# A change to a kernel

A Trainium2 kernel in raw Bass. Each change is traced through the code before it is run; then its result is given, and at the end why.

## The inputs

The reference program's inputs, by name, type and shape:

~~~text
dense_ctx: float32 [1024, 16]
ids: int32 [1024, 39]
tbl_0: float32 [1250, 16]
tbl_1: float32 [12500, 16]
tbl_2: float32 [125000, 16]
tbl_3: float32 [1000, 16]
tbl_4: float32 [125000, 16]
tbl_5: float32 [1250, 16]
tbl_6: float32 [125000, 16]
tbl_7: float32 [1250, 16]
tbl_8: float32 [125000, 16]
tbl_9: float32 [1000, 16]
tbl_10: float32 [125000, 16]
tbl_11: float32 [1250, 16]
tbl_12: float32 [125000, 16]
tbl_13: float32 [125000, 16]
tbl_14: float32 [1250, 16]
tbl_15: float32 [1250, 16]
tbl_16: float32 [125000, 16]
tbl_17: float32 [1000, 16]
tbl_18: float32 [125000, 16]
tbl_19: float32 [1000, 16]
tbl_20: float32 [12500, 16]
tbl_21: float32 [1000, 16]
tbl_22: float32 [1000, 16]
tbl_23: float32 [125000, 16]
tbl_24: float32 [1250, 16]
tbl_25: float32 [125000, 16]
tbl_26: float32 [125000, 16]
tbl_27: float32 [12500, 16]
tbl_28: float32 [1250, 16]
tbl_29: float32 [1000, 16]
tbl_30: float32 [1250, 16]
tbl_31: float32 [125000, 16]
tbl_32: float32 [125000, 16]
tbl_33: float32 [1250, 16]
tbl_34: float32 [1250, 16]
tbl_35: float32 [1000, 16]
tbl_36: float32 [12500, 16]
tbl_37: float32 [12500, 16]
tbl_38: float32 [1250, 16]
W_top1: float32 [208, 512]
b_top1: float32 [512]
W_top2: float32 [512, 256]
b_top2: float32 [256]
W_top3: float32 [256, 1]
L0_rec_W0: float32 [1521, 128]
L0_rec_W1: float32 [2496, 128]
~~~

## The kernel

This version passes the check below. Parts that the changes do not touch are left out, as marked.

~~~python
from contextlib import ExitStack
import numpy as np
import concourse.bass as bass
from concourse import mybir
ALU = mybir.AluOpType
ACT = mybir.ActivationFunctionType
AX = mybir.AxisListType
F32 = mybir.dt.float32
F32R = mybir.dt.float32r
BF16 = mybir.dt.bfloat16
I32 = mybir.dt.int32
P = 128
BATCH, FIELDS, DIM, MAPS = 1024, 39, 16, 128
NEXT = MAPS // 2
DENSE, TOP1, TOP2 = 16, 512, 256
BLOCKS = BATCH // P
QUARTERS = 4
TILES = BLOCKS * QUARTERS
DT = DIM // QUARTERS
BANK = 512
COLS = DT * P
PAIR = 2
# ... lines 23 to 26 left out
REST_AT = (0, 32, 64)
ROWS_R = REST_AT[-1] + REST
CH0 = FULL0 + 1
OWN = FULL0 - 1
PART = DIM - DT
# ... lines 32 to 37 stand in the diff
KR = LOW_AT + FPAD
TILE_EVENTS = "FVR0F0FV0HTVWFF"
FIRST_EVENTS = "FFR0F0FF0FKTWFF"
# ... lines 41 to 48 stand in the diff
XSEL = 2
SLOTS = 2
NSPLIT = 9
NLOW = 8
NPROD = 10
FILL_LEAD = 3
MULT_LEAD = 4
ACT_LEAD = 2
# ... lines 57 to 59 left out
LOW_LEAD = 1
# ... lines 61 to 64 left out
STORE_LAG = 3
# ... lines 66 to 69 left out
FIRST_FIELDS = 20
CUTS = 10
HOT_AT = (0, 1, 2, 3, 5)
# ... lines 73 to 84 stand in the diff
    found = []
    for q, events in enumerate(tiles):
        kinds = list(events)
# ... lines 88 to 96 left out
def plan():
    events, done = [], {}
    def add(kind, at):
        if kind in AHEAD and at >= TILES:
            return
        if kind in TOWER and at < 0:
            kind = "-"
        layer = layer_of(kind)
        if kind in "HKR":
# ... lines 106 to 110 left out
    for kind, tile in HEAD_EVENTS:
        add(kind, tile)
    for t in range(TILES):
        kinds = first_block()[t] if t < QUARTERS else block_events()[t % QUARTERS]
        for kind in kinds:
# ... lines 116 to 119 left out
    for kind, b in TAIL_EVENTS:
# ... lines 121 to 126 left out
    found = [[(r, two[c * P + r]) for r in range(P)] for c in range(FULL0)]
# ... lines 128 to 139 left out
def selections():
    sel = np.zeros((KR, CH0, P), np.float32)
# ... lines 142 to 155 left out
def build(nc, ids, tables, places_in, small_in, counts_in, sel_in, fold_in, w0a_in, w0b_in, w1_in, dense_in, top1_in, b1_in, top2_in, b2_in,
          top3_in, eye_in, out):
    events = plan()
    n_ev = len(events)
# ... lines 160 to 176 stand in the diff
    first, last, split_of = {}, {}, {}
# ... lines 178 to 183 stand in the diff
    def opens(e):
        return first[layer_of(events[e][0]), events[e][1]] == e
    def low_closes(tile):
        return split_of[tile] + LAG1 > last["1", tile]
    def closes(e):
        return last[layer_of(events[e][0]), events[e][1]] == e
    def prod(e):
        return (upto["steps1"][e] - 1) % NPROD
    def half(e):
# ... lines 193 to 200 stand in the diff
    with ExitStack() as ctx:
        def sb(name, shape, dt=F32):
            return ctx.enter_context(nc.sbuf_tensor(name, shape, dt))
        def sem(name):
            return ctx.enter_context(nc.semaphore(name))
        ids_now = sb("ids_now", [P, FIELDS], I32)
        ids_all = sb("ids_all", [P, BLOCKS, FIELDS], I32)
        rows = sb("rows", [P, FIELDS * DIM])
        rows_kept = sb("rows_kept", [P, DIM, FPAD])
        xrows = sb("xrows", [FPAD, XRING, COLS])
        xsel = sb("xsel", [KR, XSEL, COLS], F32R)
# ... lines 212 to 215 left out
        w0h = sb("w0h", [P, CH0, MAPS], F32R)
        w0l = sb("w0l", [P, CH0, MAPS], F32R)
        w1 = sb("w1", [P, CH1, MAPS])
        w1x = sb("w1x", [P, 2, MAPS], F32R)
        w1h = sb("w1h", [P, len(split_chunks), PAIR, MAPS], F32R)
        w1l = sb("w1l", [P, len(split_chunks), PAIR, MAPS], F32R)
        sel = sb("sel", [KR, CH0, P], F32R)
        fold = sb("fold", [P, CH0, FIELDS])
        eye = sb("eye", [P, P])
# ... lines 225 to 236 left out
        places = sb("places", [FIRST_FIELDS, P], I32)
        place_i = sb("place_i", [FIRST_FIELDS, P], I32)
        place_b = sb("place_b", [FIRST_FIELDS, P], BF16)
        eye_b = sb("eye_b", [FIRST_FIELDS, FIRST_FIELDS], BF16)
# ... lines 241 to 247 stand in the diff
        small = products[:, 2:6, :].rearrange("p n c -> p (n c)")[:, 0:FIRST_FIELDS * CUTS * DIM]
        hot = products[:, 6:9, :].rearrange("p n c -> p (n c)")[:, 0:FIRST_FIELDS * P]
# ... lines 250 to 256 stand in the diff
        all_loaded = sem("all_loaded")
        places_loaded = sem("places_loaded")
        small_loaded = sem("small_loaded")
        place_ready = sem("place_ready")
        cut_ready = sem("cut_ready")
        placed = sem("placed")
        hot_ready = sem("hot_ready")
        found = sem("found")
        masked_ready = sem("masked_ready")
        kept = sem("kept")
        own_ready = sem("own_ready")
        w_high = sem("w_high")
        w0_loaded = sem("w0_loaded")
# ... lines 270 to 277 stand in the diff
        dense_loaded = sem("dense_loaded")
        folded = sem("folded")
        w_ready = sem("w_ready")
# ... lines 281 to 287 stand in the diff
        rounded = sem("rounded")
        low_v = sem("low_v")
        low_w = sem("low_w")
        low_p = sem("low_p")
        split0_done = sem("split0_done")
# ... lines 293 to 321 left out
        def wait_low(engine, e, i):
            if events[e][0] in "HV":
                engine.wait_ge(low_p, through("low_p", e, i))
            elif events[e][0] in "KW":
                engine.wait_ge(low_w, through("low_w", e, i))
            else:
                engine.wait_ge(low_v, through("low_v", e, i))
        def wait_split(engine, e, i):
            if events[e][0] in LAYER0:
                engine.wait_ge(split0_done, through("splits0", e, i))
            else:
                engine.wait_ge(split1_done, through("splits1", e, i))
        def wait_read(engine, e, i):
            if events[e][0] == "F":
                engine.wait_ge(native_done, through("native", e, i))
            elif events[e][0] in "VW":
                wait_low(engine, e, i)
            else:
                wait_split(engine, e, i)
        def wait_halves(engine, e, i):
# ... lines 342 to 347 stand in the diff
            if e < head:
                return -1, -1, -1
            b, at = min((e - head) // per_block, BLOCKS), e - head
            at -= b * per_block
# ... lines 352 to 367 left out
        def _(sp):
            def spread_x(e, i):
                _, tile, c = events[e]
                was = user_before(e, "steps1", NPROD)
                if was is not None:
# ... lines 373 to 394 stand in the diff
                if kind_of(e - 1) == "M" and events[e - 1][1] + 1 < BLOCKS:
                    sp.wait_ge(filled, through("fills", e - 1, i))
                    load_dense(events[e - 1][1] + 1, i)
            sp.dma_start(ids_now[:], ids[0]).then_inc(ids_loaded, 16)
            sp.dma_start(places[:], places_in).then_inc(places_loaded, 16)
            sp.dma_start(counts[:], counts_in).then_inc(places_loaded, 16)
            sp.dma_start(eye[:], eye_in).then_inc(places_loaded, 16)
            sp.dma_start(small, small_in).then_inc(small_loaded, 16)
            sp.dma_start(stage_w0a, w0a_in).then_inc(w0_loaded, 16)
            sp.dma_start(stage_w0b, w0b_in).then_inc(w0_loaded, 16)
            sp.dma_start(fold[:], fold_in).then_inc(w0_loaded, 16)
            sp.dma_start(stage_sel, sel_in).then_inc(sel_loaded, 16)
            sp.dma_start(w1[:].rearrange("p c m -> p (c m)"), w1_in).then_inc(w1_loaded, 16)
            sp.dma_start(ids_all[:], ids.rearrange("b p f -> p b f")).then_inc(all_loaded, 16)
            sp.dma_start(top1[:], top1_in).then_inc(top_loaded, 16)
            sp.dma_start(top2[:], top2_in).then_inc(top_loaded, 16)
            sp.dma_start(top3[:], top3_in).then_inc(top_loaded, 16)
            sp.dma_start(b1[:], b1_in).then_inc(top_loaded, 16)
            sp.dma_start(b2[:], b2_in).then_inc(top_loaded, 16)
            sp.wait_ge(setup_v, 1)
            load_dense(0, 0)
            timeline(sp, slots_of)
            sp.wait_ge(y_ready, BLOCKS + 1)
            sp.dma_start(out, y_row[:, P:]).then_inc(stored, 16)
            sp.wait_ge(stored, 16)
        @block.gpsimd
        def _(pool):
# ... lines 422 to 428 stand in the diff
                    wait_split(pool, was, i)
                pool.wait_ge(rounded, through("rounds", e, i))
                pool.tensor_tensor(zl[:, lo(e), :], products[:, prod(e), :], zh[:, half(e), :].bitcast(F32),
                                   ALU.subtract).then_inc(low_p, 1)
            def low_last(e, i):
                was = user_before(e, "whole", NLOW)
                if was is not None:
                    wait_split(pool, was, i)
                pool.wait_ge(rounded, through("rounds", e, i))
                pool.tensor_tensor(zl[:, lo(e), 0:COLS], products[:, prod(e), COLS:WIDE],
                                   zh[:, half(e), 0:COLS].bitcast(F32), ALU.subtract).then_inc(low_p, 1)
# ... lines 440 to 446 stand in the diff
                    n, of = late.index(at), len(late) + len(free_slots(1, 0, GATHER_END))
                elif at in early and b + 1 < BLOCKS:
                    n, of = before + early.index(at), before + len(early)
                else:
                    return ()
# ... lines 452 to 460 stand in the diff
                    low1(e + LOWP_LEAD, i)
                if e < head or b >= BLOCKS:
                    return
                for f in gathers_at(b, at):
                    gather(f)
            pool.wait_ge(ids_loaded, 16)
            for f in range(FIRST_FIELDS, FIELDS):
# ... lines 468 to 503 stand in the diff
                    dve.wait_ge(hid_ready, tile + 1 + i * QUARTERS)
                uses = sum(k in LAYER1 and prod(x) == prod(e) for x, (k, _, _) in enumerate(events[:e + 1]))
                dve.wait_ge(spread[prod(e)], 48 * uses + i * (48 * a_block["steps1"] // NPROD))
                to = products[:, prod(e), :].rearrange("p (a b) -> p a b", a=PAIR)
                dve.tensor_tensor(to, to, hid[:, tile % 2:tile % 2 + 1, :].to_broadcast([P, PAIR, COLS]),
                                  ALU.mult).then_inc(multiplied, 1)
            def low0(e, i):
                was = user_before(e, "whole", NLOW)
                if was is not None:
                    wait_split(dve, was, i)
                dve.wait_ge(squared, through("steps0", e, i))
                dve.tensor_tensor(zl[:, lo(e), :], slot_of(e).rearrange("p a b -> p (a b)"),
                                  zh[:, half(e), :].bitcast(F32), ALU.subtract).then_inc(low_v, 1)
            def low_rest(e, i):
                dve.wait_ge(squared, through("steps0", e, i))
                to = zh[REST_AT[2]:ROWS_R, half(e), 0:COLS]
                dve.tensor_tensor(to, slot_of(e)[REST_AT[2]:ROWS_R, 0, :], to.bitcast(F32),
                                  ALU.subtract).then_inc(low_v, 1)
            def low1(e, i):
                was = user_before(e, "whole", NLOW)
# ... lines 524 to 528 left out
            def low_last(e, i):
                was = user_before(e, "whole", NLOW)
# ... lines 531 to 540 left out
            def sum_last(which, feat, lo, b, i, ready, part, feats):
                dve.wait_ge(ready, QUARTERS * (b + 1) + i * QUARTERS)
                dve.wait_ge(part, 2 * (b + 1) + i * 2)
                if b > 0:
                    dve.wait_ge(filled, through("fills", first["M", b - 1], i))
                dve.tensor_reduce(feat[lo:P, :], maps[lo:P, which, PART:].rearrange("p d b -> p b d"), AX.X,
                                  ALU.add).then_inc(feats, 1)
            def sum_rest():
                tile = TILES - 1
                wait_split(dve, split_of[tile], 0)
                dve.wait_ge(native_done, through("native", last["1", tile], 0))
                dve.wait_ge(cur_part, 2 * BLOCKS)
                dve.wait_ge(filled, through("fills", first["M", BLOCKS - 2], 0))
                for d in range(DT):
                    if d > 0:
                        dve.wait_ge(last_sum, d)
                    ins = dve.scalar_tensor_tensor(feat_c[:], acc[tile % 2][:, d * P:(d + 1) * P], 0.0,
                                                   maps[:, 1, PART, :] if d == 0 else feat_c[:], ALU.max, ALU.add)
# ... lines 559 to 565 stand in the diff
                if kind_of(e + LOW_LEAD) == "W":
                    low1(e + LOW_LEAD, i)
                if kind_of(e + MULT_LEAD) in tuple(LAYER1):
# ... lines 569 to 578 stand in the diff
                if (q, at) in DIRECT_PARTS:
                    sum_part(0, NEXT, DIRECT_PARTS.index((q, at)), b, i, direct_ready, direct_part)
                if (q, at) == DIRECT_LAST:
                    sum_last(0, feat_d, NEXT, b, i, direct_ready, direct_part, direct_feats)
# ... lines 583 to 592 left out
            def keep(g):
                lo, hi = g * FOUNDS, min(FIRST_FIELDS, (g + 1) * FOUNDS)
                n = hi - lo
                dve.wait_ge(found, g + 1)
                dve.tensor_tensor(masked[:, g % 2, 0:n * CUTS * DIM].rearrange("p (f d) -> p f d", d=DIM),
                                  psum[:, FOUND_AT[g], 0:n * CUTS * DIM].rearrange("p (f d) -> p f d", d=DIM),
                                  cut_hot[:, lo:hi, :].rearrange("p f c -> p (f c)").unsqueeze(2)
                                  .to_broadcast([P, n * CUTS, DIM]), ALU.mult).then_inc(masked_ready, 1)
                dve.wait_ge(masked_ready, g + 1)
                dve.tensor_reduce(rows_kept[:, :, lo:hi].rearrange("p d f -> p f d"),
# ... lines 603 to 608 stand in the diff
            dve.wait_ge(place_ready, 1)
            dve.tensor_copy(place_b[:], place_i[:]).then_inc(place_ready, 1)
            dve.wait_ge(ids_loaded, 16)
            dve.tensor_scalar(cut_i[:], ids_now[:, 0:FIRST_FIELDS], 7, None,
                              ALU.logical_shift_right).then_inc(cut_ready, 1)
            dve.wait_ge(cut_ready, 1)
            dve.tensor_copy(cut[:], cut_i[:]).then_inc(cut_ready, 1)
            dve.wait_ge(cut_ready, 2)
            dve.tensor_tensor(cut_hot[:], cut[:].unsqueeze(2).to_broadcast([P, FIRST_FIELDS, CUTS]),
                              counts[:, 1:].unsqueeze(1).to_broadcast([P, FIRST_FIELDS, CUTS]),
                              ALU.is_equal).then_inc(cut_ready, 1)
            for n in range(len(HOT_AT)):
                place_hot(n)
# ... lines 622 to 633 stand in the diff
            rest_l = slice(REST_AT[1], REST_AT[1] + REST)
# ... lines 635 to 661 stand in the diff
                wait_halves(act, e, i)
                r, n = (ROWS_R, 1) if events[e][0] == "R" else (P, PAIR)
                src = slot_of(e)[0:r, 0:n, :].rearrange("p a b -> p (a b)")
                act.activation(zh[0:r, half(e), 0:n * COLS], src, ACT.Square).then_inc(high0_ready, 1)
                act.activation(src, src, ACT.Square).then_inc(squared, 1)
            def round_high(e, i):
                act.wait_ge(multiplied, through("steps1", e, i))
                wait_halves(act, e, i)
                act.copy(zh[:, half(e), :], products[:, prod(e), :]).then_inc(rounded, 1)
            def round_last(e, i):
                act.wait_ge(multiplied, through("steps1", e, i))
                wait_halves(act, e, i)
                act.copy(zh[:, half(e), 0:COLS], products[:, prod(e), COLS:WIDE]).then_inc(rounded, 1)
            def relu0(tile, i):
                a = acc[tile % 2]
                wait_split(act, last["0", tile], i)
                if tile >= 2:
                    act.wait_ge(multiplied, through("steps1", last["1", tile - 2], i))
# ... lines 680 to 690 left out
            def copy_y(e, b, i):
                at = (b + 1) * P + i * P
                to = y_row[:, at:at + P] if isinstance(i, int) else y_row[:, bass.ds(at, P)]
                act.copy(to, slot_of(e)[0:1, 1, 0:P]).then_inc(y_ready, 1)
            def tower_pieces(e):
                kind, b, _ = events[e]
# ... lines 697 to 710 left out
            def tower(e, i):
                kind, b, _ = events[e]
# ... lines 713 to 716 left out
                if kind == "M":
                    for m in range(TOP1 // P):
                        ins = act.activation(act1[:, m, :], slot_of(e)[:, 0, m * P:(m + 1) * P], ACT.Relu,
                                             bias=b1[:, m:m + 1])
                    ins.then_inc(top1_act, 1)
                    copy_y(e, b - 1, i)
                if kind == "N":
                    for m in range(TOP2 // P):
                        ins = act.activation(act2[:, m, :], slot_of(e)[:, 0, m * P:(m + 1) * P], ACT.Relu,
                                             bias=b2[:, m:m + 1])
                    ins.then_inc(top2_act, 1)
                if kind == "Y":
                    copy_y(e, b, i)
            def slots_of(e, i):
                for tile in range(TILES):
                    if last["0", tile] + RELU_LAG == e:
                        relu0(tile, i)
                if kind_of(e + TOWER_LEAD) in tuple(TOWER):
# ... lines 735 to 741 stand in the diff
                if kind_of(e + ROUND_LEAD) in ("V", "W"):
                    round_high(e + ROUND_LEAD, i)
                for tile in range(TILES):
                    if last["1", tile] + 1 == e and tile < TILES - 1:
# ... lines 746 to 749 left out
            act.copy(sel[:].rearrange("p s m -> p (s m)"), stage_sel).then_inc(sel_ready, 1)
            act.wait_ge(w1_loaded, 16)
            act.copy(w1x[:, 0, :], w1[:, HALF, :]).then_inc(w_high, 1)
            for n, c in enumerate(split_chunks):
                act.copy(w1h[:, n], w1[:, c:c + PAIR, :]).then_inc(w_high, 1)
            act.wait_ge(folded, 1)
            act.copy(stage_own, acc[0][0:FIELDS, 0:MAPS]).then_inc(own_ready, 1)
            act.wait_ge(own_ready, 1)
            act.copy(w0h[:].rearrange("p c m -> p (c m)"), stage_w0a).then_inc(w_high, 1)
# ... lines 759 to 762 left out
        def _(pe):
            def third_layer(e, b, i):
                pe.wait_ge(top2_act, b + 2 + i)
                for q in range(TOP2 // P):
                    ins = pe.matmul(slot_of(e)[0:1, 1, 0:P], top3[:, q:q + 1], act2[:, q, :],
                                    start=(q == 0), stop=(q == TOP2 // P - 1))
                return ins
            def fill_pieces(e):
                kind, b, _ = events[e]
                if kind == "M":
# ... lines 773 to 777 left out
                    pe.wait_ge(cur_feats, BLOCKS)
# ... lines 779 to 781 left out
                if kind == "N":
                    for q in range(TOP1 // P):
                        pe.wait_ge(last_act1, q + 1)
                        for m in range(TOP2 // P):
                            ins = pe.matmul(slot_of(e)[:, m, 0:P], top2[:, q, m * P:(m + 1) * P], act1[:, q, :],
                                            start=(q == 0), stop=(q == TOP1 // P - 1))
                            if q == TOP1 // P - 1:
                                ins.then_inc(last_top2, 1)
                if kind == "Y":
                    for q in range(TOP2 // P):
                        pe.wait_ge(last_act2, q + 1)
                        ins = pe.matmul(slot_of(e)[0:1, 1, 0:P], top3[:, q:q + 1], act2[:, q, :],
                                        start=(q == 0), stop=(q == TOP2 // P - 1))
# ... lines 795 to 805 stand in the diff
                        pe.wait_ge(y_ready, b + 1 + i)
                    else:
                        pe.wait_ge(top2_act, b + 2 + i)
                to = slot_of(e)
# ... lines 810 to 812 left out
                if kind == "M":
# ... lines 814 to 817 left out
                    for m in range(TOP1 // P):
                        for q, f in enumerate((feat_c, feat_d)):
                            ins = pe.matmul(to[:, 0, m * P:(m + 1) * P], top1[:, q, m * P:(m + 1) * P], f[:],
                                            start=(q == 0), stop=(q == 1))
                    ins.then_inc(filled, 1)
                    return
                if kind == "N":
                    pe.wait_ge(top1_act, tile + 1 + i)
                    for m in range(TOP2 // P):
                        for q in range(TOP1 // P):
                            ins = pe.matmul(to[:, 0, m * P:(m + 1) * P], top2[:, q, m * P:(m + 1) * P], act1[:, q, :],
# ... lines 829 to 848 stand in the diff
                kind, tile, _ = events[e]
                if opens(e) and kind in LAYER0 and tile >= 2:
                    pe.wait_ge(cur_ready, tile - 1 + i * QUARTERS)
                if opens(e) and kind in LAYER1:
                    pe.wait_ge(direct_ready, tile + 1 + i * QUARTERS)
            def native(e, i):
                kind, tile, c = events[e]
                wait_acc(e, i)
                pe.wait_ge(multiplied, through("steps1", e, i))
                chunks = range(PAIR if kind == "F" else 1)
                for n in chunks:
                    ins = pe.matmul(acc[tile % 2], w1[:, c + n, :], products[:, prod(e), n * COLS:(n + 1) * COLS],
                                    start=(opens(e) and n == 0),
                                    stop=(closes(e) and n == chunks[-1] and not low_closes(tile)))
# ... lines 863 to 873 stand in the diff
                for n in range(PAIR):
                    ins = pe.matmul(acc[tile % 2], w0h[:, c + n, :], zl[:, lo(e), n * COLS:(n + 1) * COLS],
                                    start=False, stop=(closes(e) and n == PAIR - 1))
                ins.then_inc(split0_done, 1)
            def rest0(e, i):
                _, tile, c = events[e]
# ... lines 880 to 886 stand in the diff
                pe.matmul(acc[tile % 2], w1x[:, 0, :], zh[:, half(e), 0:COLS], start=False, stop=False)
                pe.matmul(acc[tile % 2], w1x[:, 1, :], zl[:, lo(e), 0:COLS], start=False,
# ... lines 889 to 894 stand in the diff
                        pe.matmul(acc[tile % 2], w[:, split_chunks.index(c), n, :],
                                  zh[:, half(e), n * COLS:(n + 1) * COLS], start=False, stop=False)
            def low1(e, i):
                _, tile, c = events[e]
                wait_low(pe, e, i)
                for n in range(PAIR):
                    ins = pe.matmul(acc[tile % 2], w1h[:, split_chunks.index(c), n, :],
# ... lines 902 to 910 stand in the diff
                if kind_of(e) == "R":
                    rest0(e, i)
                if kind_of(e - LAG1) in ("H", "K"):
# ... lines 914 to 916 left out
                if kind_of(e) in ("F", "H", "K"):
                    native(e, i)
                if kind_of(e) == "0":
                    high0(e, i)
# ... lines 921 to 928 stand in the diff
                ins = pe.matmul(psum[:, HOT_AT[f // HOTS], f % HOTS * P:(f % HOTS + 1) * P],
                                eye_b[:, f:f + 1].to_broadcast([FIRST_FIELDS, P]), place_b[:], start=True, stop=True)
                if f % HOTS == HOTS - 1:
                    ins.then_inc(placed, 1)
            pe.wait_ge(small_loaded, 16)
            width = CUTS * DIM
            for f in range(FIRST_FIELDS):
                pe.wait_ge(hot_ready, f // HOTS + 1)
                ins = pe.matmul(psum[:, FOUND_AT[f // FOUNDS], f % FOUNDS * width:(f % FOUNDS + 1) * width],
                                hot[:, f * P:(f + 1) * P], small[:, f * width:(f + 1) * width], start=True, stop=True)
                if f % FOUNDS == FOUNDS - 1 or f == FIRST_FIELDS - 1:
                    ins.then_inc(found, 1)
            pe.wait_ge(setup_v, 3)
            for c in range(CH0):
                ins = pe.matmul(acc[0][0:FIELDS, 0:MAPS], fold[:, c, :], stage_w0a[:, c * MAPS:(c + 1) * MAPS],
# ... lines 944 to 952 stand in the diff
    import concourse.bacc as bacc
    from concourse.bass_utils import run_bass_kernel_spmd
    nc = bacc.Bacc("TRN2", target_bir_lowering=False, num_devices=1)
    arrays = {}
    def given(name, a):
        a = np.ascontiguousarray(a)
        arrays[name] = a
        return nc.dram_tensor(name, a.shape, mybir.dt.from_np(a.dtype), kind="ExternalInput").ap()
# ... lines 961 to 968 left out
    small = small.reshape(CUTS, P, FIRST_FIELDS, DIM).transpose(1, 2, 0, 3).reshape(P, -1)
    counts = np.concatenate([np.arange(P)[:, None], np.tile(np.arange(CUTS), (P, 1))], axis=1).astype(np.float32)
    ids = np.asarray(inputs["ids"])[:, order].reshape(BLOCKS, P, FIELDS)
    w0 = np.asarray(inputs["L0_rec_W0"]).reshape(FIELDS, FIELDS, MAPS)[order][:, order].reshape(-1, MAPS)
# ... lines 973 to 980 stand in the diff
    top1[:, 0] = t1[NEXT:NEXT + MAPS]
    top1[NEXT:, 1] = t1[0:NEXT]
    top1[0:DENSE, 1] = t1[NEXT + MAPS:]
    args = [
# ... lines 985 to 1001 left out
        nc.dram_tensor("y_dram", (1, BATCH), F32, kind="ExternalOutput").ap(),
# ... lines 1003 to 1006 left out
~~~

## The check

Each version is built for the chip and then run in the instruction-level simulator with its race detector on. The run must end, and the outputs must be finite and agree with the reference within bounds. A version can fail by a data race, a semaphore race, a deadlock, NaN or inf, wrong values, a read of memory that it has not written, or a refusal by the build. The simulator fills memory that was never written with NaN and refuses most reads of bytes that still belong to an earlier tile.

## Change 1, to the kernel above

~~~diff
--- before.py
+++ after.py
@@ -32,6 +32,7 @@
 CH1 = -(-FIELDS // 2)
 FPAD = 2 * CH1
 HALF = CH1 - 1
+TWICE = FPAD - 3
 QUARTER = P // 4
 SPREADS = ((QUARTER, NEXT, 0), (0, QUARTER, 1), (P - QUARTER, QUARTER, 1))
 LOW_AT = 64
@@ -41,8 +42,10 @@
 FIRST_TILES = 2
 TOWER_AT = {1: (12, "M"), 2: (13, "N")}
 AHEAD = {"F": 0, "H": 0, "K": 0, "V": 0, "W": 0, "0": 1, "R": 1, "T": 2}
+TRANSPOSED = "TQ"
 LAYER0, LAYER1, SPLIT1, WHOLE, TOWER = "0R", "FHKVW", "HKVW", "0HKVW", "MNY"
-HEAD_EVENTS = [("T", 0), ("R", 0), ("0", 0), ("0", 0), ("0", 0), ("T", 1)] + [("-", None)] * 3
+HEAD_EVENTS = [("Q", 0), ("0", 0), ("T", 0), ("0", 0), ("R", 0), ("0", 0), ("T", 1)] + [("-", None)] * 3
+HEAD_SLOTS = (0, 1, 0, 2, 1, 0, 1)
 TAIL_EVENTS = [("-", None)] * 6 + [(k, BLOCKS - 1) for k in TOWER]
 RING = 4
 XRING = 2
@@ -73,12 +76,14 @@
 HOTS = FIRST_FIELDS // len(HOT_AT)
 FOUND_AT = (6, 7, 0, 1, 2, 3, 5)
 FOUNDS = -(-FIRST_FIELDS // len(FOUND_AT))
-LAY_OUT_AT = (27, 34)
-GATHER_AT = (30, 54)
+LAY_OUT_AT = {27: (0,), 34: (1, 2)}
+GATHER_AT = {30: 0, 54: 2}
 GATHER_END = 30
-FIELD_PARTS = ((0, FIRST_FIELDS), (FIRST_FIELDS, FIELDS))
-AWAKE = 48
-AWAKE_AT = {-2: 7, 0: 5}
+FIELD_PARTS = ((0, FIRST_FIELDS), (FIRST_FIELDS, 33), (33, FIELDS))
+EARLY = 2
+EARLY_ROWS = 32
+AWAKE = 30
+AWAKE_AT = {-2: 7, 1: 5}
 def layer_of(kind):
     return "1" if kind in LAYER1 else "0" if kind in LAYER0 else kind
 def with_tower(tiles):
@@ -160,17 +165,19 @@
     head = len(HEAD_EVENTS)
     per_block = sum(map(len, block_events()))
     block_at = [head + per_block * b for b in range(BLOCKS)]
-    counted = {"fills": "T" + LAYER0 + TOWER, "slots": "T" + LAYER0 + TOWER, "copies": "T", "steps0": LAYER0,
+    counted = {"fills": TRANSPOSED + LAYER0 + TOWER, "slots": TRANSPOSED + LAYER0 + TOWER, "copies": TRANSPOSED,
+               "selected": TRANSPOSED, "steps0": LAYER0,
                "splits": LAYER0 + SPLIT1, "whole": WHOLE, "splits0": LAYER0, "splits1": SPLIT1, "steps1": LAYER1,
                "native": "FHK", "rounds": SPLIT1, "low_v": "0R", "low_w": "KW", "low_p": "HV"}
     upto = {}
     for name, kinds in counted.items():
         n, upto[name] = 0, []
-        for kind, _, _ in events:
-            n += kind in kinds
+        for kind, tile, _ in events:
+            n += kind in kinds and not (name == "copies" and (kind, tile) == ("T", 0))
             upto[name].append(n)
     a_block = {name: to[block_at[2]] - to[block_at[1]] for name, to in upto.items()}
-    assert not (a_block["slots"] % SLOTS or a_block["splits"] % NSPLIT or a_block["steps1"] % NPROD or a_block["whole"] % NLOW)
+    assert len(FIELD_PARTS) == 3 and not (a_block["slots"] % SLOTS or a_block["splits"] % NSPLIT or a_block["steps1"] % NPROD or a_block["whole"] % NLOW)
+    first_split = next(e for e, event in enumerate(events) if event[0] in "VW")
     split_chunks = sorted({c for kind, _, c in events if kind in "VW"})
     def through(name, e, i):
         return upto[name][e] + i * a_block[name]
@@ -178,6 +185,7 @@
     for e, (kind, tile, c) in enumerate(events):
         layer = layer_of(kind)
         first.setdefault((layer, tile), e)
+        first.setdefault((kind, tile), e)
         last[layer, tile] = e
         if kind in SPLIT1:
             split_of[tile] = e
@@ -193,8 +201,24 @@
         return (upto["splits"][e] - 1) % NSPLIT
     def lo(e):
         return (upto["whole"][e] - 1) % NLOW
+    def slot_no(e):
+        n = upto["slots"][e]
+        return HEAD_SLOTS[n - 1] if n <= len(HEAD_SLOTS) else n % SLOTS
     def slot_of(e):
-        return slot[(upto["slots"][e] - 1) % SLOTS]
+        return slot[slot_no(e)]
+    def slot_user_before(e):
+        users = [x for x in range(e) if events[x][0] in counted["slots"] and slot_no(x) == slot_no(e)]
+        return users[-1] if users else None
+    def xbuf(e):
+        return (upto["selected"][e] - 1) % XSEL
+    def rows_for(e):
+        kind, tile, c = events[e]
+        return first["Q", 0] if tile == 0 and c < EARLY * PAIR else first["T", tile]
+    def last_reader(e):
+        return max(x for x, event in enumerate(events) if event[0] in LAYER0 and event[1] == events[e][1]
+                   and rows_for(x) == e)
+    def stores(tile):
+        return 16 * (tile // RING + 1 + (tile % RING == 0))
     def user_before(e, name, back):
         n = upto[name][e] - back
         return None if n < 1 else upto[name].index(n)
@@ -241,7 +265,7 @@
         cut_i = sb("cut_i", [P, FIRST_FIELDS], I32)
         cut = sb("cut", [P, FIRST_FIELDS])
         cut_hot = sb("cut_hot", [P, FIRST_FIELDS, CUTS])
-        x_dram = nc.dram_tensor("x_dram", (RING, 2, CH1, COLS), F32, kind="Internal").ap()
+        x_dram = nc.dram_tensor("x_dram", (RING, FPAD, COLS), F32, kind="Internal").ap()
         stage_sel = maps[:].rearrange("p a d b -> p (a d b)")[0:KR, 0:CH0 * P]
         stage_w0a = products[:, 1, 0:CH0 * MAPS]
         stage_w0b = products[:, 0, 0:CH0 * MAPS]
@@ -250,7 +274,7 @@
         masked = products[:, 9, :].rearrange("p (a c) -> p a c", a=2)[:, :, 0:FOUNDS * CUTS * DIM]
         stage_own = stage_w0a[0:FIELDS, OWN * MAPS:(OWN + 1) * MAPS]
         psum = ctx.enter_context(nc.psum_tensor("psum", [P, 8, BANK], F32))
-        slot = [psum[:, PAIR * s:PAIR * s + PAIR, :] for s in range(SLOTS)]
+        slot = [psum[:, at:at + PAIR, :] for at in (0, PAIR, 6)]
         acc = [psum[:, 4 + s, :] for s in range(2)]
         hid = psum[:, 6:8, :]
         ids_loaded = sem("ids_loaded")
@@ -270,8 +294,8 @@
         w1_loaded = sem("w1_loaded")
         sel_loaded = sem("sel_loaded")
         top_loaded = sem("top_loaded")
-        gathered = [sem(f"gathered{n}") for n in range(2)]
-        laid_out = [sem(f"laid_out{n}") for n in range(2)]
+        gathered = [sem(f"gathered{n}") for n in range(3)]
+        laid_out = [sem(f"laid_out{n}") for n in range(3)]
         setup_v = sem("setup_v")
         spread = [sem(f"spread{n}") for n in range(NPROD)]
         x_stored = [sem(f"x_stored{n}") for n in range(RING)]
@@ -281,7 +305,10 @@
         sel_ready = sem("sel_ready")
         filled = sem("filled")
         copied = sem("copied")
+        x_ready = sem("x_ready")
         x_split = sem("x_split")
+        late_rows = sem("late_rows")
+        w1_low = sem("w1_low")
         high0_ready = sem("high0_ready")
         squared = sem("squared")
         multiplied = sem("multiplied")
@@ -342,6 +369,8 @@
             was = user_before(e, "splits", NSPLIT)
             if was is not None:
                 wait_split(engine, was, i)
+        def part_of(f):
+            return next(n for n, (lo, hi) in enumerate(FIELD_PARTS) if lo <= f < hi)
         def kind_of(e):
             return events[e][0] if 0 <= e < n_ev else None
         def tile_slot(e):
@@ -373,22 +402,30 @@
                     wait_read(sp, was, i)
                 if opens(e) and tile == 0:
                     sp.wait_ge(x_stored[0], 16)
+                if tile == 0 and 2 * (c + PAIR) > EARLY_ROWS:
+                    sp.wait_ge(x_stored[0], stores(0))
                 for at, n, h in SPREADS:
                     if at == P - QUARTER and closes(e) and tile + 1 < TILES:
-                        sp.wait_ge(x_stored[(tile + 1) % RING], 16 * ((tile + 1) // RING + 1) + i * 16)
-                    src = x_dram[tile % RING, h, c:c + PAIR, :]
+                        sp.wait_ge(x_stored[(tile + 1) % RING], stores(tile + 1) + i * 16)
+                    src = x_dram[tile % RING, 2 * c + PAIR * h:2 * c + PAIR * h + PAIR, :]
                     sp.dma_start(products[at:at + n, prod(e), :].rearrange("p (n c) -> p n c", n=PAIR),
                                  src.partition_broadcast(n)).then_inc(spread[prod(e)], 16)
             def store_x(e, i):
-                tile = events[e][1]
-                sp.wait_ge(copied, through("copies", e, i))
-                sp.dma_start(x_dram[tile % RING].rearrange("h n c -> (h n) c"),
-                             xrows[:, tile % XRING, :]).then_inc(x_stored[tile % RING], 16)
+                kind, tile, _ = events[e]
+                lo, hi = (0, EARLY_ROWS) if kind == "Q" else (EARLY_ROWS if tile == 0 else 0, FPAD)
+                if (kind, tile) == ("T", 0):
+                    sp.wait_ge(late_rows, 1)
+                else:
+                    sp.wait_ge(copied, through("copies", e, i))
+                sp.dma_start(x_dram[tile % RING, lo:hi, :],
+                             xrows[lo:hi, tile % XRING, :]).then_inc(x_stored[tile % RING], 16)
             def load_dense(b, i):
                 src = dense_in[b] if isinstance(i, int) else dense_in[bass.ds(b + i, 1)].rearrange("a d n -> (a d) n")
                 sp.dma_start(feat_d[0:DENSE, :], src).then_inc(dense_loaded, 16)
             def slots_of(e, i):
-                if kind_of(e - STORE_LAG) == "T":
+                if e - 2 * STORE_LAG == first["T", 0]:
+                    store_x(first["T", 0], i)
+                if kind_of(e - STORE_LAG) in tuple(TRANSPOSED) and e - STORE_LAG != first["T", 0]:
                     store_x(e - STORE_LAG, i)
                 if kind_of(e + SPREAD_LEAD) in tuple(LAYER1):
                     spread_x(e + SPREAD_LEAD, i)
@@ -422,7 +459,7 @@
             def gather(f):
                 pool.indirect_dma_start(rows[:, f * DIM:(f + 1) * DIM], None, tables[f],
                                         bass.IndirectOffsetOnAxis(ap=ids_now[:, f:f + 1],
-                                                                  axis=0)).then_inc(gathered[f >= FIRST_FIELDS], 16)
+                                                                  axis=0)).then_inc(gathered[part_of(f)], 16)
             def low1(e, i):
                 was = user_before(e, "whole", NLOW)
                 if was is not None:
@@ -440,7 +477,7 @@
             def free_slots(b, lo, hi):
                 return [at for at in range(lo, hi) if kind_of(block_at[b] + at + LOWP_LEAD) not in ("H", "V")]
             def gathers_at(b, at):
-                late = free_slots(1, GATHER_AT[0], per_block)
+                late = free_slots(1, min(GATHER_AT), per_block)
                 early = free_slots(min(b, 1), 0, GATHER_END)
                 before = 0 if b == 0 else len(late)
                 if at in late and b + 2 < BLOCKS:
@@ -452,9 +489,8 @@
                 return range(FIELDS * n // of, FIELDS * (n + 1) // of)
             def slots_of(e, i):
                 b, at = place_of(e)
-                for part in range(2):
-                    if e >= head and at == GATHER_AT[part] and b + 2 < BLOCKS:
-                        pool.wait_ge(laid_out[part], b + 2 + i)
+                if e >= head and at in GATHER_AT and b + 2 < BLOCKS:
+                    pool.wait_ge(laid_out[GATHER_AT[at]], b + 2 + i)
                 if kind_of(e + LOWP_LEAD) == "H":
                     low_last(e + LOWP_LEAD, i)
                 if kind_of(e + LOWP_LEAD) == "V":
@@ -468,36 +504,48 @@
                 gather(f)
             pool.wait_ge(laid_out[0], 1)
             pool.wait_ge(laid_out[1], 1)
+            pool.wait_ge(laid_out[2], 1)
+            for n, c in enumerate(split_chunks):
+                pool.wait_ge(w_high, n + 2)
+                pool.tensor_tensor(w1l[:, n], w1[:, c:c + PAIR, :], w1h[:, n].bitcast(F32),
+                                   ALU.subtract).then_inc(w1_low, 1)
             timeline(pool, slots_of)
         @block.vector
         def _(dve):
             rows_df = rows[:].rearrange("p (f d) -> p d f", d=DIM)
-            def lay_out(b, part, i):
-                lo, hi = FIELD_PARTS[part]
-                here = b == 0 and part == 0
+            def lay_out(b, parts, i):
+                lo, hi = FIELD_PARTS[parts[0]][0], FIELD_PARTS[parts[-1]][1]
+                here = b == 0 and lo == 0
                 if here:
                     dve.wait_ge(kept, len(FOUND_AT))
-                else:
-                    dve.wait_ge(gathered[part], 16 * (hi - lo) * (b + part) + i * (16 * (hi - lo)))
+                for part in parts:
+                    n = 16 * (FIELD_PARTS[part][1] - FIELD_PARTS[part][0])
+                    if not here:
+                        dve.wait_ge(gathered[part], n * (b + (part > 0)) + i * n)
                 if b > 0:
                     dve.wait_ge(filled, through("fills", first["T", QUARTERS * b - 1], i))
                 if b + 1 < BLOCKS:
                     at = (b + 1) * FIELDS + lo + i * FIELDS
                     flat = ids_all[:].rearrange("p b f -> p (b f)")
-                    dve.tensor_copy(ids_now[:, lo:hi], flat[:, at:at + hi - lo] if isinstance(i, int) else
-                                    flat[:, bass.ds(at, hi - lo)])
+                    ins = dve.tensor_copy(ids_now[:, lo:hi], flat[:, at:at + hi - lo] if isinstance(i, int) else
+                                          flat[:, bass.ds(at, hi - lo)])
                 if here:
-                    dve.tensor_copy(rows_kept[:, :, FIELDS:FPAD],
-                                    rows_kept[:, :, HALF:HALF + 1]).then_inc(laid_out[part], 1)
+                    ins.then_inc(laid_out[0], 1)
                     return
-                if lo <= HALF < hi:
-                    dve.tensor_copy(rows_kept[:, :, FIELDS:FPAD], rows_df[:, :, HALF:HALF + 1])
-                dve.tensor_copy(rows_kept[:, :, lo:hi], rows_df[:, :, lo:hi]).then_inc(laid_out[part], 1)
+                if lo <= TWICE < hi:
+                    dve.tensor_copy(rows_kept[:, :, FIELDS:FPAD], rows_df[:, :, TWICE:TWICE + 1])
+                dve.tensor_copy(rows_kept[:, :, lo:hi], rows_df[:, :, lo:hi]).then_inc(laid_out[parts[-1]], 1)
             def split_x(e, i):
-                tile = events[e][1]
-                dve.wait_ge(copied, through("copies", e, i))
-                dve.tensor_tensor(xsel[LOW_AT:KR, tile % XSEL, :], slot_of(e)[0:FPAD, 0, :],
-                                  xsel[0:FPAD, tile % XSEL, :].bitcast(F32), ALU.subtract).then_inc(x_split, 1)
+                kind, tile, _ = events[e]
+                if tile == 0:
+                    dve.wait_ge(x_ready, through("selected", e, i))
+                else:
+                    dve.wait_ge(copied, through("copies", e, i))
+                dve.tensor_tensor(xsel[LOW_AT:KR, xbuf(e), :], slot_of(e)[0:FPAD, 0, :],
+                                  xsel[0:FPAD, xbuf(e), :].bitcast(F32), ALU.subtract).then_inc(x_split, 1)
+                if (kind, tile) == ("T", 0):
+                    dve.tensor_copy(xrows[EARLY_ROWS:FPAD, 0, :],
+                                    slot_of(e)[EARLY_ROWS:FPAD, 0, :]).then_inc(late_rows, 1)
             def multiply(e, i):
                 _, tile, _ = events[e]
                 if opens(e):
@@ -559,7 +607,9 @@
                     ins.then_inc(cur_feats if d == DT - 1 else last_sum, 1)
             def slots_of(e, i):
                 b, at = place_of(e)
-                if kind_of(e + LOW_LEAD) == "R":
+                if e == first["R", 0]:
+                    low_rest(e, i)
+                if kind_of(e + LOW_LEAD) == "R" and e + LOW_LEAD != first["R", 0]:
                     low_rest(e + LOW_LEAD, i)
                 if kind_of(e + LOW_LEAD) == "K":
                     low_last(e + LOW_LEAD, i)
@@ -569,10 +619,12 @@
                     multiply(e + MULT_LEAD, i)
                 if kind_of(e + LOW0_LEAD) == "0":
                     low0(e + LOW0_LEAD, i)
-                if kind_of(e + LOW_LEAD) == "T":
+                if kind_of(e + LOW_LEAD) in tuple(TRANSPOSED):
                     split_x(e + LOW_LEAD, i)
                 if e >= head and at in LAY_OUT_AT and b + 1 < BLOCKS:
-                    lay_out(b + 1, LAY_OUT_AT.index(at), i)
+                    lay_out(b + 1, LAY_OUT_AT[at], i)
+                if e == 0:
+                    lay_out(0, (2,), 0)
                 sums(e, i)
             def sums(e, i):
                 b, q, at = tile_slot(e)
@@ -603,6 +655,7 @@
                                   masked[:, g % 2, 0:n * CUTS * DIM].rearrange("p (f c d) -> p f d c", f=n, d=DIM),
                                   AX.X, ALU.add).then_inc(kept, 1)
             dve.memset(feat_d[0:NEXT, :], 0.0).then_inc(setup_v, 1)
+            dve.memset(rows_kept[:, :, FIELD_PARTS[2][0]:FPAD], 0.0)
             dve.wait_ge(places_loaded, 48)
             dve.tensor_copy(eye_b[:], eye[0:FIRST_FIELDS, 0:FIRST_FIELDS])
             dve.tensor_scalar(place_i[:], places[:], P - 1, None, ALU.bitwise_and).then_inc(place_ready, 1)
@@ -622,12 +675,13 @@
             dve.memset(act2[:], 0.0).then_inc(top2_act, 1)
             dve.memset(xsel[:].bitcast(F32), 0.0)
             dve.memset(w1x[NEXT:P, 1, :].bitcast(F32), 0.0)
+            dve.wait_ge(cut_ready, 3)
+            keep(0)
             dve.wait_ge(w0_loaded, 48)
             dve.tensor_tensor(stage_w0a, stage_w0a, stage_w0b, ALU.add).then_inc(setup_v, 1)
             dve.wait_ge(setup_v, 2)
             dve.tensor_scalar(stage_w0a, stage_w0a, 0.5, None, ALU.mult).then_inc(setup_v, 1)
-            dve.wait_ge(cut_ready, 3)
-            for g in range(len(FOUND_AT)):
+            for g in range(1, len(FOUND_AT)):
                 keep(g)
             w0h_flat = w0h[:].rearrange("p c m -> p (c m)")
             w0l_flat = w0l[:].rearrange("p c m -> p (c m)")
@@ -635,27 +689,29 @@
             dve.wait_ge(w1_loaded, 16)
             dve.tensor_copy(w1x[0:NEXT, 1, :], w1[0:NEXT, HALF, :])
             dve.wait_ge(w_high, len(split_chunks) + 2)
-            for n, c in enumerate(split_chunks):
-                dve.tensor_tensor(w1l[:, n], w1[:, c:c + PAIR, :], w1h[:, n].bitcast(F32), ALU.subtract)
             dve.tensor_tensor(w1x[NEXT:P, 0, :], w1[NEXT:P, HALF, :], w1x[NEXT:P, 0, :].bitcast(F32), ALU.subtract)
             dve.tensor_tensor(w0l_flat, stage_w0a, w0h_flat.bitcast(F32), ALU.subtract).then_inc(setup_v, 1)
             dve.wait_ge(setup_v, 4)
             dve.tensor_copy(w0h[rest_l, FULL0, :], w0l[rest_l, FULL0, :].bitcast(F32)).then_inc(w_ready, 1)
             dve.wait_ge(all_loaded, 16)
-            lay_out(0, 0, 0)
-            lay_out(0, 1, 0)
+            lay_out(0, (0,), 0)
+            lay_out(0, (1,), 0)
             timeline(dve, slots_of)
         @block.scalar
         def _(act):
             def copy_out(e, i):
-                tile = events[e][1]
+                kind, tile, _ = events[e]
                 act.wait_ge(filled, through("fills", e, i))
-                if tile >= XSEL:
-                    act.wait_ge(filled, through("fills", last["0", tile - XSEL], i))
-                act.copy(xsel[0:FPAD, tile % XSEL, :], slot_of(e)[0:FPAD, 0, :])
+                was = user_before(e, "selected", XSEL)
+                if was is not None:
+                    act.wait_ge(filled, through("fills", last_reader(was), i))
+                act.copy(xsel[0:FPAD, xbuf(e), :], slot_of(e)[0:FPAD, 0, :]).then_inc(x_ready, 1)
+                if (kind, tile) == ("T", 0):
+                    return
+                if kind == "Q":
+                    act.wait_ge(x_split, through("selected", e, i))
                 if tile >= XRING:
-                    n = (tile - XRING) // RING + 1
-                    act.wait_ge(x_stored[(tile - XRING) % RING], 16 * n + i * 16)
+                    act.wait_ge(x_stored[(tile - XRING) % RING], stores(tile - XRING) + i * 16)
                 act.copy(xrows[:, tile % XRING, :], slot_of(e)[0:FPAD, 0, :]).then_inc(copied, 1)
             def square(e, i):
                 act.wait_ge(filled, through("fills", e, i))
@@ -735,7 +791,7 @@
                     tower(e + TOWER_LEAD, i)
                 if kind_of(e + ACT_LEAD) in tuple(LAYER0):
                     square(e + ACT_LEAD, i)
-                if kind_of(e + ACT_LEAD) == "T":
+                if kind_of(e + ACT_LEAD) in tuple(TRANSPOSED):
                     copy_out(e + ACT_LEAD, i)
                 if kind_of(e + ROUND_LEAD) in ("H", "K"):
                     round_last(e + ROUND_LEAD, i)
@@ -795,11 +851,15 @@
                     ins.then_inc(last_top3, 1)
             def fill(e, i):
                 kind, tile, c = events[e]
-                was = user_before(e, "slots", SLOTS)
+                was = slot_user_before(e)
                 if was is not None:
                     of, b = events[was][:2]
-                    if of == "T":
-                        pe.wait_ge(x_split, through("copies", was, i))
+                    if of in TRANSPOSED:
+                        pe.wait_ge(x_split, through("selected", was, i))
+                        if was == first["T", 0]:
+                            pe.wait_ge(late_rows, 1)
+                        else:
+                            pe.wait_ge(copied, through("copies", was, i))
                     elif of in LAYER0:
                         wait_low(pe, was, i)
                     elif of == "M":
@@ -829,20 +889,22 @@
                                             start=(q == 0), stop=(q == TOP1 // P - 1))
                     ins.then_inc(filled, 1)
                     return
-                if kind == "T":
+                if kind in TRANSPOSED:
                     pe.wait_ge(laid_out[0], tile // QUARTERS + 1 + i)
-                    pe.wait_ge(laid_out[1], tile // QUARTERS + 1 + i)
+                    if kind == "Q":
+                        pe.wait_ge(laid_out[1], 1)
+                    else:
+                        pe.wait_ge(laid_out[2], tile // QUARTERS + 1 + i)
                     flat = rows_kept[:].rearrange("p d f -> p (d f)")
                     for d in range(DT):
                         at, n = (tile % QUARTERS * DT + d) * FPAD, 2 * FPAD if d == 0 else FPAD
                         ins = pe.transpose(to[0:n, 0, d * P:(d + 1) * P], flat[:, at:at + n], eye[:])
                     ins.then_inc(filled, 1)
                     return
-                if opens(e):
-                    pe.wait_ge(x_split, through("copies", first["T", tile], i))
+                pe.wait_ge(x_split, through("selected", rows_for(e), i))
                 for n in range(1 if kind == "R" else PAIR):
                     r = ROWS_R if kind == "R" else P
-                    ins = pe.matmul(to[0:r, n, :], sel[:, c + n, 0:r], xsel[:, tile % XSEL, :],
+                    ins = pe.matmul(to[0:r, n, :], sel[:, c + n, 0:r], xsel[:, xbuf(rows_for(e)), :],
                                     start=True, stop=True)
                 ins.then_inc(filled, 1)
             def wait_acc(e, i):
@@ -863,11 +925,13 @@
                 ins.then_inc(native_done, 1)
             def high0(e, i):
                 _, tile, c = events[e]
+                if e == first["0", 0]:
+                    pe.wait_ge(w_ready, 1)
                 pe.wait_ge(high0_ready, through("steps0", e, i))
                 for n in range(PAIR):
                     for w in (w0h, w0l):
                         pe.matmul(acc[tile % 2], w[:, c + n, :], zh[:, half(e), n * COLS:(n + 1) * COLS],
-                                  start=False, stop=False)
+                                  start=(opens(e) and n == 0 and w is w0h), stop=False)
             def low0(e, i):
                 _, tile, c = events[e]
                 wait_low(pe, e, i)
@@ -880,7 +944,7 @@
                 wait_acc(e, i)
                 wait_low(pe, e, i)
                 pe.matmul(acc[tile % 2], w0h[0:ROWS_R, c, :], zh[0:ROWS_R, half(e), 0:COLS],
-                          start=True, stop=False).then_inc(split0_done, 1)
+                          start=opens(e), stop=False).then_inc(split0_done, 1)
             def last1(e, i):
                 tile = events[e][1]
                 wait_low(pe, e, i)
@@ -889,6 +953,8 @@
                           stop=False).then_inc(split1_done, 1)
             def high1(e, i):
                 _, tile, c = events[e]
+                if e == first_split:
+                    pe.wait_ge(w1_low, len(split_chunks))
                 pe.wait_ge(rounded, through("rounds", e, i))
                 for n in range(PAIR):
                     for w in (w1h, w1l):
@@ -902,9 +968,9 @@
                                     zl[:, lo(e), n * COLS:(n + 1) * COLS], start=False,
                                     stop=(low_closes(tile) and e == split_of[tile] and n == PAIR - 1))
                 ins.then_inc(split1_done, 1)
-            def stay_awake(times):
+            def stay_awake(times, to):
                 for _ in range(times):
-                    pe.matmul(hid[:, 1, 0:P], eye[:], eye[:], start=True, stop=True)
+                    pe.matmul(to, eye[:], eye[:], start=True, stop=True)
             def slots_of(e, i):
                 if kind_of(e - LAG0) == "0":
                     low0(e - LAG0, i)
@@ -921,8 +987,8 @@
                 if kind_of(e) in ("V", "W"):
                     high1(e, i)
                 if e in AWAKE_AT:
-                    stay_awake(AWAKE_AT[e])
-                if kind_of(e + FILL_LEAD) in tuple("T" + LAYER0 + TOWER):
+                    stay_awake(AWAKE_AT[e], acc[1][:, 0:P])
+                if kind_of(e + FILL_LEAD) in tuple(TRANSPOSED + LAYER0 + TOWER):
                     fill(e + FILL_LEAD, i)
             pe.wait_ge(place_ready, 2)
             for f in range(FIRST_FIELDS):
@@ -944,9 +1010,8 @@
                                 start=(c == 0), stop=(c == CH0 - 1))
             ins.then_inc(folded, 1)
             pe.wait_ge(kept, FOUND_AT.index(7) + 1)
-            stay_awake(AWAKE)
+            stay_awake(AWAKE, hid[:, 1, 0:P])
             pe.wait_ge(sel_ready, 1)
-            pe.wait_ge(w_ready, 1)
             pe.wait_ge(top_loaded, 5 * 16)
             timeline(pe, slots_of)
 def kernel(**inputs):
@@ -973,8 +1038,9 @@
     w1 = np.asarray(inputs["L0_rec_W1"]).reshape(FIELDS, NEXT, MAPS)[order].reshape(-1, MAPS)
     a, b = weight_rows()
     p = np.arange(P)[:, None]
-    field = np.arange(CH1)[None, :] + CH1 * (np.abs(2 * p + 1 - P) > NEXT)
-    field[field >= FIELDS] = HALF
+    chunk = np.arange(CH1)[None, :]
+    field = 2 * PAIR * (chunk // PAIR) + chunk % PAIR + PAIR * (np.abs(2 * p + 1 - P) > NEXT)
+    field[field >= FIELDS] = TWICE
     w1_at = field * NEXT + p % NEXT
     t1 = np.asarray(inputs["W_top1"])
     top1 = np.zeros((P, 2, TOP1), t1.dtype)
~~~

### Trace

1. Hunks in order.
 - Constants: `TWICE = FPAD - 3`, which is 37 with FPAD 40. The head becomes Q,0,T,0,R,0,T plus three "-" (10 events), with `HEAD_SLOTS`. There are three `FIELD_PARTS`: 0–20, 20–33, 33–39.
 - Counters: new `selected`; `copies` skips (T,0). New `slot_no`, `xbuf`, `rows_for`, `last_reader`, `stores`.
 - Memory: `x_dram` becomes (RING, FPAD, COLS). A third slot covers PSUM banks 6–7, which are also `hid`.
 - Semaphores: third `gathered` and `laid_out`, plus `x_ready`, `late_rows`, `w1_low`.
 - SP: split store of tile 0 and new spread source rows.
 - Pool: computes `w1l`; waits on laid_out[2].
 - DVE: layout in parts, late-row copy, memset of `rows_kept` 33:40, earlier `keep(0)`, moved first `low_rest`.
 - ACT: `copy_out`.
 - PE: slot waits, `start=` flags, moved `w_ready`, `stay_awake` target.
 - Host: `field` permutation.

2. Field permutation. SP reads rows `2 * c + PAIR * h` and the next one. For even c, the host gives field `2*PAIR*(c//2) + n + 2h` = 2c+n+2h, the same rows. Chunk 19 with h=0 is field 37, and with h=1 is 39, replaced by `TWICE`=37. Column 39 of `rows_kept` is copied from field 37. Both halves of chunk HALF thus hold one field, which the `w1x` high/low halves need.

3. Does Q use fields not yet present? Event 1 (c=0) and event 3 (c=2) read Q's rows, that is chunks 0–3, 512 pairs. If pairs are ordered by their larger field, 496 pairs use fields 0–31 and the remaining 16 reach field 32, so 33 fields suffice, equal to the part boundary. The lines ordering `two` are left out; the numbers agree with that order. Unfilled fields 33–39 are zeros from `dve.memset(rows_kept[:, :, FIELD_PARTS[2][0]:FPAD], 0.0)`, ahead of the DVE increments of laid_out that PE awaits, so no NaN enters.

4. Can DVE overwrite rows_kept 33:40 while PE still transposes Q? `lay_out(0, (2,), 0)` runs at e=0 with b=0, so it has no `filled` wait. At e=-1 DVE runs `split_x(Q)`, which waits x_ready 1. ACT raises that after `filled` 1, from Q's last transpose. The Trainium skill states that matmuls complete in program order, so all four transposes are finished.

5. Head cycle by hand. PE e=-3 fills Q (slot 0), needing laid_out[0] and [1], issued before the DVE timeline. At e=-2 it fills event 1 (slot 1), needing x_split 1. At e=-1 it fills T0 (slot 0), needing x_split 1, copied 1, laid_out[2] 1.
 ACT e=-2 copies Q to xsel, waits x_split 1, then copies xrows and raises copied to 1. DVE e=-1 needs only x_ready 1. DVE e=0 then supplies laid_out[2], needing Pool gathers already issued.
 PE e=0 fills event 3 (slot 2) from Q. At e=1 it fills R (slot 1), needing event 1's low_v and x_split 2. DVE e=1 supplies x_split 2 after ACT e=0. PE e=2 fills event 5 in slot 0, needing late_rows 1. PE e=3 fills T1 in slot 1, needing low_v 3, and `low_rest` at DVE e=4 depends only on the fill at PE e=1.

6. Hidden `LOW0_LEAD`: with 2, low0(1) would precede split_x(Q) in DVE slot -1 and wait for a fill that itself needs that split. With 0 or 1 no cycle exists. The value is unseen. Moving the first `low_rest` from e=3 to e=4 keeps count order for lead 0 (low0(3) at 3, low_rest at 4, low0(5) at 5), and also for lead 1.

7. xsel reuse: Q has buffer 0, T0 buffer 1, T1 buffer 0. T1's ACT copy waits fills through `last_reader(Q)` = event 3. T2 reuses buffer 1 after event 5. T0 has `user_before` 2-2=0, hence no predecessor. All match.

8. xrows rows 32:40: ACT's Q copy writes them, then DVE's late copy. T0's fill waits copied 1, and its result reaches DVE through x_ready 2, which orders the two writers. SP stores rows 0:32 at e=3 after copied 1, and 32:40 at e=8 after late_rows. T1's copies count is 2, as T0 is excluded.

9. x_stored[0]: could the wait for 16 be met by mixed increments? The skill warns that two DMAs in flight on one semaphore can do that. The first spread, for event 10, must be issued no later than e=6, since `multiply` has lead 4. That is ahead of the T0 store at e=8 on SP. The unchanged lead had to leave the old store at e=3 before the old spread (first F at 9), so it is at most 6, and the new spread is at e=4 or later, after Q's store. Rows above 31 (c=16, 18) wait for `stores(0)`=32; event 20's spread falls at e=14–16. Tile 4 gives 48.

10. Slot 2 against `hid`. Event 3 writes banks 6–7 after kept 7 (via laid_out[0]). `relu0(0)` waits split0_done for event 5, reaching all four tile-0 increments, and low0(3) is among them. The head `stay_awake` now goes to acc[1], bank 5, whose found data was read by then; tile 1 opens it later with start. After count 7 (slot 1), count 8 gives slot 0, so alternation holds.

11. acc[0]: event 1 opens, with `start` only for n=0 and w0h; rest0 uses start=False. `w_ready` is waited there, after the fold result was read by ACT through own_ready. If LAG0 is 2, R's increment precedes event 3's. The first reader, relu0, waits for four, and later zh or zl reuse follows hid_ready, so this reorder loses no data.

12. Pool `w1l`: ACT raises w_high to 1 for w1x and n+2 for chunk n, matching the waits. Operands lie in SBUF. PE waits `w1_low` at the first V/W, before w1l is read. Pool's laid_out[2] wait depends on no later Pool work.

13. Later layout: parts (1,2) at slot 34 raise laid_out[2] only; PE's T and Pool's slot 54 both wait that one. Block 1 expects gathered[1] 13·16·2 and [2] 6·16·2, while part 0 expects 20·16; each fits. `keep(0)` touches only products 9, banks and rows_kept, apart from stage_w0a in products 1. Spreads into products still follow Q's layout, after DVE finished stage_w0a.

14. Weighing: no printed line yields a fault. The riskiest access is the rewrite of rows_kept under Q's transpose, closed by `dve.wait_ge(x_ready, through("selected", e, i))`. The remaining risk is the hidden leads and pair order. The forecast is that the check will pass.

Verdict before the run: it passes the check (chance of passing: 77 in 100).

### Result

The version passed the check. It also gave the right result on a Trainium2 chip.

## Why change 1 passed

A near version failed with a data race:

~~~text
PsumBankConflict: PSUM bank conflict (core 0): PE WRITE(psum) and the earlier DVE READ(psum) both use PSUM bank 5, partitions 0-31, and nothing orders them: the earlier instruction is DVE instruction #31 and engine PE is only synchronized with DVE instructions through #22.
Prior Instruction I-1575 : DVE TensorTensor wait:S[found]>=7 out=[dt.float32@products_set+9216:[[10240, 128], [1, 320]]] in=[dt.float32@psum_set+2560:[[4096, 128], [1, 320]], dt.float32@cut_hot_set+180:[[200, 128], [1, 20], [0, 16]]] op=AluOpType.mult  update:S[masked_ready]++1
[cut]
~~~

From that version to this one:

~~~diff
--- before.py
+++ after.py
@@ -538,5 +538,8 @@
             def split_x(e, i):
                 kind, tile, _ = events[e]
-                dve.wait_ge(x_ready, through("selected", e, i))
+                if tile == 0:
+                    dve.wait_ge(x_ready, through("selected", e, i))
+                else:
+                    dve.wait_ge(copied, through("copies", e, i))
                 dve.tensor_tensor(xsel[LOW_AT:KR, xbuf(e), :], slot_of(e)[0:FPAD, 0, :],
                                   xsel[0:FPAD, xbuf(e), :].bitcast(F32), ALU.subtract).then_inc(x_split, 1)
@@ -544,9 +547,4 @@
                     dve.tensor_copy(xrows[EARLY_ROWS:FPAD, 0, :],
                                     slot_of(e)[EARLY_ROWS:FPAD, 0, :]).then_inc(late_rows, 1)
-            def split_x(e, i):
-                tile = events[e][1]
-                dve.wait_ge(copied, through("copies", e, i))
-                dve.tensor_tensor(xsel[LOW_AT:KR, tile % XSEL, :], slot_of(e)[0:FPAD, 0, :],
-                                  xsel[0:FPAD, tile % XSEL, :].bitcast(F32), ALU.subtract).then_inc(x_split, 1)
             def multiply(e, i):
                 _, tile, _ = events[e]
@@ -711,4 +709,6 @@
                 if (kind, tile) == ("T", 0):
                     return
+                if kind == "Q":
+                    act.wait_ge(x_split, through("selected", e, i))
                 if tile >= XRING:
                     act.wait_ge(x_stored[(tile - XRING) % RING], stores(tile - XRING) + i * 16)
@@ -989,5 +989,5 @@
                 if e in AWAKE_AT:
                     stay_awake(AWAKE_AT[e], acc[1][:, 0:P])
-                if kind_of(e + FILL_LEAD) in tuple("T" + LAYER0 + TOWER):
+                if kind_of(e + FILL_LEAD) in tuple(TRANSPOSED + LAYER0 + TOWER):
                     fill(e + FILL_LEAD, i)
             pe.wait_ge(place_ready, 2)
~~~

The change could most easily break at the keep-awake matmuls. `stay_awake(AWAKE_AT[e], acc[1][:, 0:P])` now writes bank 5 at e=-2, while the `w_ready` wait before PE's timeline is gone. The last `keep` (g=6, `FOUND_AT[6]` = 5) reads that bank. PE's wait before the timeline is `kept` >= 2, which covers bank 7 but not `keep(6)`.

What orders it is Q's fill at e=-3. It waits `pe.wait_ge(laid_out[0], tile // QUARTERS + 1 + i)`, and DVE raises `laid_out[0]` only after `dve.wait_ge(kept, len(FOUND_AT))`, that is 7.

The near version's filter was `tuple("T" + LAYER0 + TOWER)`, which leaves out Q. PE then reached e=-2, where `stay_awake` precedes the fill call, without that wait. The message gives a PE write to bank 5 against a DVE read waiting `found` >= 7, at offset 2560 = 5·512: `keep(6)`. The printed part does not name the PE instruction; it is likely the first `stay_awake` matmul of the timeline.

The rule is in the message (same bank and partitions, nothing orders them). The Trainium skill also states that two engines in one bank and quadrant collide.

The trace in hindsight. The forecast was right. Step 10 decided it: bank 5's "found data was read by then", with "kept 7 (via laid_out[0])" named there for banks 6–7. It quoted no line for bank 5, and step 14 ranked another access riskiest.

Step 13 is false in "touches only products 9, banks and rows_kept": `keep` also reads `cut_hot`, harmlessly, after `cut_ready` 3.

Step 3 rested on the left-out order of `two`, step 6 on the unprinted `LOW0_LEAD`, and step 11 on `LAG0`. Step 9's "no later than e=6" is a guess about `SPREAD_LEAD`, since DVE would merely wait longer. The pass settles these doubts for the checker, and the correct chip result is reported separately.

To carry over. When a change removes a PE wait and moves filler matmuls to another PSUM bank, find which earlier PE wait now covers that bank's last reader, and check that the dispatch filter still issues the call holding that wait.
